# A change to a kernel

A Trainium2 kernel in raw Bass. Each change is traced through the code before it is run; then its result is given, and at the end why.

## The inputs

From the reference program:

~~~python
kernel_name = 'mk_adaln_ffn_d2_seqx_r8_b57a33'
~~~

The reference program's inputs, by name, type and shape:

~~~text
x: float32 [128, 32, 512]
cond_128: float32 [128, 128]
fside_S_0: float32 [32]
L0_cond_weight: float32 [32, 8, 9]
L0_cond_c_weight: float32 [32, 128]
L0_ffn_W_gate: float32 [512, 8]
L0_ffn_b_gate: float32 [8]
L0_ffn_W_e: float32 [8, 512, 512]
L0_ffn_b_e: float32 [8, 512]
L1_cond_W0: float32 [128, 128]
L1_cond_b0: float32 [128]
L1_cond_W1: float32 [128, 128]
L1_cond_b1: float32 [128]
L1_cond_W2: float32 [128, 8]
L1_cond_b2: float32 [8]
L1_cond_weight: float32 [8, 32, 32, 1]
L1_cond_bias_k: float32 [8, 32]
L1_ffn_qweight: int32 [64, 512]
L1_ffn_scales: float32 [512, 1]
L1_ffn_zeros: float32 [512, 1]
L1_ffn_bias: float32 [512]
~~~

## The kernel

This version passes the check below. Parts that the changes do not touch are left out, as marked.

~~~python
from contextlib import ExitStack
import numpy as np
import concourse.bass as bass
from concourse import mybir
F32 = mybir.dt.float32
BF16 = mybir.dt.bfloat16
F32R = mybir.dt.float32r
I32 = mybir.dt.int32
U32 = mybir.dt.uint32
ALU = mybir.AluOpType
ACT = mybir.ActivationFunctionType
AX = mybir.AxisListType
P = 128
N, C, L = 128, 32, 512
SUB = P // C
NG = N // SUB
TAPS, PAD, CG = 9, 4, 8
PH = L // P
B = 32
MH = P // B
SHIFTS = 3
KW = TAPS + 2 * (PH - 1)
E = 8
REGION = P + N * C
NT = (2 * N * C - E) // P + E
SURE = 2 * N * C // P
U = 4
XR = 4
RK = 2 * B
def live(i, n):
    return not isinstance(i, int) or 0 <= i < n
def wait(eng, sem, value):
    if not isinstance(value, int) or value > 0:
        eng.wait_ge(sem, value)
def stepped(eng, step, first, lo, hi, last):
    assert (hi - lo) % U == 0 and lo % U == 0
    for i in range(first, lo):
        step(i, i % U)
    with eng.Fori(0, (hi - lo) // U) as k:
        base = k * U + lo
        for j in range(U):
            step(base + j, j)
    for i in range(hi, last):
        step(i, i % U)
def ring_count(i, j, ring):
    return (i - j % ring) * (16 // ring) + 16
def build_program(nc, x, cond, fside, conv_w, ctx_w, w_gate, b_gate, w_e, b_e,
                  w0, b0, w1, b1, w2, b2, mix_w, mix_b, qweight, scales, zeros, bias, out):
    ctx = ExitStack()
    with ctx:
        def sb(name, shape, dt=F32):
            return ctx.enter_context(nc.sbuf_tensor(name, shape, dt))
        def sem(name):
            return ctx.enter_context(nc.semaphore(name))
        def dram(name, shape):
            return nc.dram_tensor(name, shape, F32, kind="Internal").ap()
# ... lines 57 to 62 left out
        out_g = out.rearrange("(g s) c l -> g (s c) l", s=SUB)
        we = sb("we", [P, E, PH, L])
        be_bc = sb("be_bc", [P, E, L])
        ctx_bc = sb("ctx_bc", [P, N * C])
        mixb_row = ctx_bc[0:2, :]
        mix_bd = sb("mix_bd", [P, NG, P])
        wq = sb("wq", [P, 4, L], F32R)
        scale_bc = sb("scale_bc", [P, L])
        zero_bc = sb("zero_bc", [P, L])
        bias_bc = sb("bias_bc", [P, L])
        xt = sb("xt", [P, XR, L])
        ring_a = sb("ring_a", [P, 2, L])
        phases = sb("phases", [P, 2, SUB, P + 2])
        hT = sb("hT", [P, 2, L])
        htok = sb("htok", [P, U, L])
        ring_b = sb("ring_b", [P, U, L])
        orow = sb("orow", [P, 2, L])
        ident = sb("ident", [P, P])
        before = sb("before", [P, P], BF16)
        ones = sb("ones", [P, P], BF16)
        wconv = sb("wconv", [P, SHIFTS, PH, C])
        wfull = sb("wfull", [C, C, KW])
        wg = sb("wg", [P, PH, P])
        bg_bc = sb("bg_bc", [P, E])
        iota_e = sb("iota_e", [P, E])
        region = sb("region", [P, E])
        lane = sb("lane", [P, 1])
        base = sb("base", [P, E])
        logit = sb("logit", [P, E])
        top = sb("top", [P, E])
        topi = sb("topi", [P, E], U32)
        chosen1 = sb("chosen1", [P, E])
        chosen = sb("chosen", [P, U, E], BF16)
        rank = sb("rank", [P, E])
        picked = sb("picked", [P, 2, E])
        expert_of = sb("expert_of", [P, NG, 2])
        row_of = sb("row_of", [P, NG, 2])
        row_i = sb("row_i", [P, U, 2], I32)
        tint = sb("tint", [P, E], I32)
        tshift = sb("tshift", [P, E], I32)
        prefix = sb("prefix", [P, 4, 2 * E])
        tstart = sb("tstart", [P, E])
        offs = sb("offs", [P, E])
        doffs = sb("doffs", [P, E])
        mask = sb("mask", [P, E])
        mprod = sb("mprod", [P, E])
        tsum = sb("tsum", [P, 4])
        used = sb("used", [P, 1])
# ... lines 111 to 140 left out
        mix_sb = sb("mix_sb", [N, C, C])
        wsel = htok[0:C, 1:4, :].rearrange("o a (b q i) -> o (a b) q i", q=PH, i=C)
        words = sb("words", [P, L], I32)
        y_t = we[:, 0, :, :]
        part = we[:, 1, :, :]
        found = we[:, 2:4, :, :].rearrange("p e q n -> p (e q) n").rearrange("p (g k) n -> p g k n", k=2)
        high = sb("high", [P, 2, L], F32R)
        low = sb("low", [P, 2, L], F32R)
        cls = sb("cls", [P, P])
        is_sum = sb("is_sum", [P, P])
        sel_b = sb("sel_b", [2, P])
        ones_r = sb("ones_r", [P, RK], F32R)
        cls_i = sb("cls_i", [P, 1], I32)
        cls_p = sb("cls_p", [P, 1])
        term = sb("term", [P, 3])
        ysum = sb("ysum", [P, 2])
        ysum_cols = sb("ysum_cols", [P, 2, P])
        terms_t = sb("terms_t", [RK, 2, P], F32R)
        terms_w = sb("terms_w", [RK, L], F32R)
        lane_i = sb("lane_i", [P, 1], I32)
        odd_i = sb("odd_i", [P, 1], I32)
        odd = sb("odd", [P, 1])
        even = sb("even", [P, 1])
        bank = [ctx.enter_context(nc.psum_tensor(f"bank{i}", [P, 512], F32)) for i in range(8)]
        ps_ph, ps_conv, ps_tok, ps_gate, ps_rank, ps_misc = (
            bank[1], bank[2:4], bank[4], bank[5], bank[6], bank[7])
        ps_exp = bank[2:4]
        ps_w = bank[4:7]
        ps_kernels = bank[0:2]
        ps_mix, ps_lin, ps_terms, ps_low = bank[4:6], bank[2:4], bank[6:8], bank[0:2]
        ident_ready = sem("ident_ready")
        pads_ready = sem("pads_ready")
        consts = sem("consts")
        mixbd_zero = sem("mixbd_zero")
        mixb_one = sem("mixb_one")
        wfull_zero = sem("wfull_zero")
        convw_in = sem("convw_in")
        cond_in = sem("cond_in")
        fs_in = sem("fs_in")
        gate_in = sem("gate_in")
        bg_in = sem("bg_in")
        mlp_in = sem("mlp_in")
        q_in = sem("q_in")
        be_in = sem("be_in")
        we_in = sem("we_in")
        x_in = [sem(f"x_in{i}") for i in range(XR)]
        dve_taps = sem("dve_taps")
        act_taps = sem("act_taps")
        wT_done = sem("wT_done")
        wconv_ready = sem("wconv_ready")
        condT_done = sem("condT_done")
        condT_ready = sem("condT_ready")
        ctx_mm = sem("ctx_mm")
        ctx_ready = sem("ctx_ready")
        ctx_out = sem("ctx_out")
        ctx_in = [sem(f"ctx_in{i}") for i in range(2)]
        deq = sem("deq")
        xT_ready = sem("xT_ready")
        ph_done = sem("ph_done")
        ph_ready = sem("ph_ready")
        conv_done = sem("conv_done")
        hT_ready = sem("hT_ready")
        gate_done = sem("gate_done")
        tok_done = sem("tok_done")
        tok_ready = sem("tok_ready")
        logit_ready = sem("logit_ready")
        top_ready = sem("top_ready")
        topi_ready = sem("topi_ready")
        expert_ready = sem("expert_ready")
        chosen1_ready = sem("chosen1_ready")
        chosen_ready = sem("chosen_ready")
        rank_done = sem("rank_done")
        rank_ready = sem("rank_ready")
        base_ready = sem("base_ready")
        row_ready = sem("row_ready")
        rowi_ready = sem("rowi_ready")
        scatter_go = sem("scatter_go")
        scattered = [sem(f"scattered{i}") for i in range(U)]
        table = sem("table")
        tab_done = sem("tab_done")
        tab_ready = sem("tab_ready")
# ... lines 222 to 235 left out
        gathered = [sem(f"gathered{i}") for i in range(U)]
        x3_in = [sem(f"x3_in{i}") for i in range(XR)]
        ya_ready = sem("ya_ready")
        y_ready = sem("y_ready")
        ysum_ready = sem("ysum_ready")
        mixed_done = sem("mixed_done")
        terms_done = sem("terms_done")
        high_ready = sem("high_ready")
        thigh_ready = sem("thigh_ready")
        low_ready = sem("low_ready")
        tlow_ready = sem("tlow_ready")
        lin_done = sem("lin_done")
        low_done = sem("low_done")
        colsum_done = sem("colsum_done")
        scaled_ready = sem("scaled_ready")
        part_ready = sem("part_ready")
        out_ready = sem("out_ready")
        out_out = [sem(f"out_out{i}") for i in range(2)]
        N_CONSTS = 12
        WARM_START, WARM, WARM_END = 8, 34, 42
        N_NIBBLES = 7 + 4 * 2
        N_DEQ = N_NIBBLES + 3 + 3 + 3 + 9
        CTX_FIRST = 2 * P
        zeros_t = orow[:, 0, :]
        lo1, hi1 = U, NG - 2 * U
        lo3, hi3 = U, NG - U
        lo2, hi2 = 2 * U, NT // U * U - 2 * U
        block = ctx.enter_context(nc.Block())
        def pick_taps(copy, phases_of, taps_ready):
            for t in range(SHIFTS):
                for p in phases_of:
                    k0 = PH * t - p + PH - 1
                    ins = copy(wsel[:, t * PH + p, :, :], wfull[:, :, k0:k0 + PH].rearrange("o i q -> o q i"))
                ins.then_inc(taps_ready, 1)
        @block.sync
        def _(sp):
            sp.dma_start(cond_sb[:, :], cond).then_inc(cond_in, 16)
            sp.dma_start(cw_sb[:, :], ctx_w).then_inc(cond_in, 16)
            sp.wait_ge(wfull_zero, 1)
            for s in range(C // CG):
                rows = slice(s * CG, (s + 1) * CG)
                sp.dma_start(wfull[rows, rows, PH - 1:PH - 1 + TAPS], conv_w[rows]).then_inc(convw_in, 16)
            for g in range(XR):
                sp.dma_start(xt[:, g, :], x_g[g]).then_inc(x_in[g], 16)
# ... lines 280 to 282 left out
            ctx_row = ctx_d.rearrange("(a n) c -> a (n c)", a=1)
            for i, cols in enumerate((slice(0, CTX_FIRST), slice(CTX_FIRST, N * C))):
                sp.dma_start(ctx_bc[:, cols], ctx_row[:, cols].to_broadcast((P, cols.stop - cols.start))).then_inc(ctx_in[i], 16)
            def load_we(e):
                return sp.dma_start(we[:, bass.ds(e, 1), :, :].rearrange("m a p n -> m (a p n)"),
                                    w_e[bass.ds(e, 1)].rearrange("a (m p) n -> m (a p n)", p=PH)).then_inc(we_in, 16)
            def zero_head(e):
                return sp.dma_start(lists_d[bass.ds(e * REGION, P), :], zeros_t).then_inc(head_out, 16)
            sp.wait_ge(consts, N_CONSTS)
            load_we(0)
            zero_head(0)
# ... lines 294 to 304 left out
            def list_step(s, j):
                a = s + 3
                if live(a, NT):
                    ja = (j + 3) % U
                    sp.reg_load(row_reg, tab[0:1, bass.ds(a, 1)])
                    row = sp.snap(row_reg, min_val=0, max_val=E * REGION - P)
                    wait(sp, lT_ready, a - 3)
                    for mh in range(MH):
                        sp.dma_start(htok[mh * B:(mh + 1) * B, ja, :].rearrange("r (h n) -> r h n", h=MH),
                                     lists_d[bass.ds(row, P), mh * P:(mh + 1) * P].rearrange("(h r) n -> r h n", r=B)
                                     ).then_inc(list_in[ja], 16)
            stepped(sp, list_step, -3, lo2, hi2 - U, NT - 3)
            def row_step(g, j):
                a = g + 6
                if live(a, NG):
                    ja = (j + 6) % U
                    wait(sp, ya_ready, a - 3)
                    sp.dma_start(xt[:, ja, :], x_g[bass.ds(a, 1)].rearrange("a p l -> p (a l)")).then_inc(x3_in[ja], 16)
                if live(g, NG):
                    wait(sp, out_ready, g + 1)
                    sp.dma_start(out_g[bass.ds(g, 1)].rearrange("a p l -> p (a l)"), orow[:, j % 2, :]).then_inc(out_out[j % 2], 16)
            stepped(sp, row_step, -6, lo3, hi3 - U, NG)
            for s in out_out:
                sp.wait_ge(s, 16 * (NG // 2))
        @block.gpsimd
        def _(pool):
            pool.memset(ident[:, :], 0.0).then_inc(ident_ready, 1)
            pool.wait_ge(ident_ready, 1)
            pool.affine_select(out=ident[:, :], in_=ident[:, :], compare_op=ALU.not_equal, fill=1.0, base=0,
                               pattern=[[-1, P]], channel_multiplier=1).then_inc(ident_ready, 1)
            for edge in (0, P + 1):
                pool.memset(phases[:, :, :, edge:edge + 1], 0.0).then_inc(pads_ready, 1)
            pool.memset(wg[:, :, :], 0.0).then_inc(consts, 1)
            pool.memset(before[:, :], 1.0).then_inc(consts, 1)
            pool.wait_ge(consts, 2)
            pool.dma_start(wg[:, :, 0:E], w_gate.rearrange("(m p) e -> m p e", p=PH)).then_inc(gate_in, 16)
            pool.affine_select(out=before[:, :], in_=before[:, :], compare_op=ALU.is_ge, fill=0.0, base=-1,
                               pattern=[[1, P]], channel_multiplier=-1).then_inc(consts, 1)
            pool.memset(ones[:, :], 1.0).then_inc(consts, 1)
            exact = dict(allow_small_or_imprecise_dtypes=True)
            pool.iota(iota_e[:, :], pattern=[[1, E]], base=0, channel_multiplier=0, **exact).then_inc(consts, 1)
            pool.iota(region[:, :], pattern=[[REGION, E]], base=P, channel_multiplier=0, **exact).then_inc(consts, 1)
            pool.iota(base[:, :], pattern=[[REGION, E]], base=P, channel_multiplier=0, **exact).then_inc(consts, 1)
            pool.iota(lane[:, :], pattern=[[0, 1]], base=0, channel_multiplier=1, **exact).then_inc(consts, 1)
            pool.iota(lane_i[:, :], pattern=[[0, 1]], base=0, channel_multiplier=1).then_inc(consts, 1)
            pool.iota(cls[:, :], pattern=[[0, P // B], [1, B // 2], [0, 2]], base=0, channel_multiplier=0, **exact).then_inc(consts, 1)
            pool.memset(prefix[:, :, :], 0.0).then_inc(consts, 1)
            pool.memset(zeros_t, 0.0).then_inc(consts, 1)
            for dst, src in ((w0_sb[:, :], w0), (w1_sb[:, :], w1), (w2_sb[:, :], w2),
                             (b0_sb[:, :], b0.rearrange("(n a) -> n a", a=1)),
                             (b1_sb[:, :], b1.rearrange("(n a) -> n a", a=1)),
                             (b2_bc[:, :], b2.rearrange("(a e) -> a e", a=1).to_broadcast((P, E))),
                             (mixw_sb, mix_w.rearrange("k o i a -> k (o i a)")),
# ... lines 358 to 360 left out
            def scatter_step(g, j):
                wait(pool, tok_ready, g + 1)
                wait(pool, rowi_ready, g + 1)
                pool.sem_inc(scatter_go, 1)
                for k in range(2):
                    pool.indirect_dma_start(lists_d, bass.IndirectOffsetOnAxis(ap=row_i[:, j, k:k + 1], axis=0),
                                            htok[:, j, :], None, bounds_check=E * REGION - 1,
                                            oob_is_err=False).then_inc(scattered[j], 16)
            stepped(pool, scatter_step, 0, lo1, hi1, NG)
# ... lines 370 to 372 left out
            def gather(g, j):
                wait(pool, gidx_ready, g + 1)
                wait(pool, y_ready, g - 3)
                pool.sem_inc(gather_go, 1)
                for k in range(2):
                    pool.indirect_dma_start(found[:, j, k, :], None, result_d,
                                            bass.IndirectOffsetOnAxis(ap=gidx[:, j, k:k + 1], axis=0),
                                            bounds_check=NT * P - 1, oob_is_err=False).then_inc(gathered[j], 16)
            def step3(g, j):
                if live(g + 4, NG):
                    gather(g + 4, (j + 4) % U)
                a = g - 1
                if live(a, NG):
                    ja = (j - 1) % U
                    wait(pool, part_ready, a + 1)
                    wait(pool, out_out[ja % 2], (a - ja % 2) * 8)
                    pool.tensor_tensor(orow[:, ja % 2, :], part[:, ja, :], y_t[:, ja, :], ALU.add).then_inc(out_ready, 1)
            stepped(pool, step3, -4, lo3, hi3 - U, NG + 1)
        @block.scalar
        def _(act):
            act.dma_start(fs_bc[:, :], fside.rearrange("(a c) -> a c", a=1).to_broadcast((P, C))).then_inc(fs_in, 16)
            act.wait_ge(ident_ready, 2)
            act.copy(g0[:, 0:1], ident[:, 0:1])
            act.wait_ge(convw_in, 16 * (C // CG))
            pick_taps(act.copy, range(PH // 2, PH), act_taps)
            def step1(g, j):
                a = g + 1
                if live(a, NG):
                    wait(act, ph_done, a + 1)
                    wait(act, conv_done, a - 1)
                    act.copy(phases[:, (j + 1) % 2, :, 1:P + 1].rearrange("k s (h l) -> k h s l", h=MH),
                             ps_ph[:, :].rearrange("k (h s l) -> k h s l", h=MH, s=SUB)).then_inc(ph_ready, 1)
                a = g - 1
                if live(a, NG):
                    ja = (j - 1) % U
                    wait(act, tok_done, a + 1)
                    wait(act, scattered[ja], (a - ja) * (32 // U))
                    act.copy(htok[:, ja, :].rearrange("t (h p l) -> t p h l", h=MH, p=PH),
                             ps_tok[:, :].rearrange("t (p h l) -> t p h l", p=PH, h=MH)).then_inc(tok_ready, 1)
                if isinstance(g, int) and g == -1:
                    act.dma_start(bg_bc[:, :], b_gate.rearrange("(a e) -> a e", a=1).to_broadcast((P, E))).then_inc(bg_in, 16)
                    for u in range(2):
                        act.dma_start(words[u:P:2, :], qweight).then_inc(q_in, 16)
                    act.dma_start(scale_bc[:, :], scales.rearrange("n a -> a n").to_broadcast((P, L))).then_inc(q_in, 16)
                    act.dma_start(zero_bc[:, :], zeros.rearrange("n a -> a n").to_broadcast((P, L))).then_inc(q_in, 16)
                    act.dma_start(bias_bc[:, :], bias.rearrange("(a n) -> a n", a=1).to_broadcast((P, L))).then_inc(q_in, 16)
                if isinstance(g, int) and g == lo1 - 1:
                    act.dma_start(be_bc[:, :, :].rearrange("p e n -> p (e n)"),
                                  b_e.rearrange("(a e) n -> a (e n)", a=1).to_broadcast((P, E * L))).then_inc(be_in, 16)
                if isinstance(g, int) and g >= hi1:
                    if g == hi1:
                        act.wait_ge(mlp_in, 16 * 8)
                        act.wait_ge(mlp_mm, 1)
                        act.activation(g0[:, :], ps_misc[:, 0:N], ACT.Gelu, bias=b0_sb[:, 0:1]).then_inc(mlp_ev, 1)
                    if g == hi1 + 1:
                        act.wait_ge(mlp_mm, 2)
                        act.activation(g1[:, :], ps_misc[:, 0:N], ACT.Gelu, bias=b1_sb[:, 0:1]).then_inc(mlp_ev, 1)
                    if g == hi1 + 3:
                        act.wait_ge(mlp_ev, 5)
                        act.activation(att_x[:, :], att[:, :], ACT.Exp, accum_out=att_s[:, 0:1]).then_inc(mlp_ev, 1)
# ... lines 433 to 438 left out
            def step2(s, j):
                a = s
                if live(a, NT):
                    wait(act, sum_ready, a + 1)
                    wait(act, result_out[j], (a - j) * (16 // U))
                    act.activation(ring_b[:, j, :], ring_a[:, j % 2, :], ACT.Relu, scale=0.5).then_inc(result_ready, 1)
                    wait(act, result_ready, a + 1)
                    act.dma_start(result_d[bass.ds(a * P, P), :], ring_b[:, j, :]).then_inc(result_out[j], 16)
# ... lines 447 to 456 left out
            def step3(g, j):
                if live(g, NG):
                    wait(act, terms_done, g + 1)
                    wait(act, low_done, g - 1)
                    act.copy(terms_t[:, j % 2, :], ps_terms[j % 2][0:RK, 0:P]).then_inc(thigh_ready, 1)
                a = g + 1
                if live(a, NG):
                    ja = (j + 1) % 2
                    wait(act, mixed_done, a + 1)
                    wait(act, lin_done, a - 1)
                    act.copy(high[:, ja, :], ps_mix[ja][:, :]).then_inc(high_ready, 1)
                a = g + 2
                if live(a, NG):
# ... lines 470 to 474 left out
                if live(a, NG):
                    ja = (j + 6) % U
                    wait(act, gathered[ja], (a - ja) * (32 // U))
                    act.copy(gidx[:, ja, :], place_i[:, bass.ds(a, 1), :].rearrange("p a k -> p (a k)")).then_inc(gidx_ready, 1)
            act.wait_ge(place_ready, 1)
            stepped(act, step3, -6, lo3, hi3 - U, NG)
        @block.vector
        def _(dve):
            def transpose_x(a, ja):
                wait(dve, x_in[ja], ring_count(a, ja, XR))
                wait(dve, ph_done, a - 1)
                dve.transpose(ring_a[:, ja % 2, :].rearrange("m (h q i) -> m q h i", h=MH, q=PH),
                              xt[:, ja, :].rearrange("c (h l q) -> c q h l", h=MH, q=PH)).then_inc(xT_ready, 1)
            dve.memset(wfull[:, :, :], 0.0).then_inc(wfull_zero, 1)
            dve.wait_ge(condT_done, 2)
            dve.tensor_copy(condT[:, :], ps_misc[:, 0:N]).then_inc(condT_ready, 1)
            dve.tensor_copy(cwT[:, :], ps_misc[:, N:N + C]).then_inc(condT_ready, 1)
            dve.wait_ge(ctx_mm, 1)
            dve.wait_ge(fs_in, 16)
            dve.tensor_tensor(ctx_sb[:, :], ps_misc[:, 0:C], fs_bc[:, :], ALU.add).then_inc(ctx_ready, 1)
            dve.wait_ge(convw_in, 16 * (C // CG))
            pick_taps(dve.tensor_copy, range(PH // 2), dve_taps)
# ... lines 497 to 500 left out
            deqs = [0]
            def deq_step(ins):
                deqs[0] += 1
                ins.then_inc(deq, 1)
                dve.wait_ge(deq, deqs[0])
            def odd_even():
                deq_step(dve.tensor_scalar(odd_i[:, :], lane_i[:, :], 1, None, ALU.bitwise_and))
                deq_step(dve.tensor_copy(odd[:, :], odd_i[:, :]))
                deq_step(dve.tensor_scalar(even[:, :], odd[:, :], -1.0, 1.0, ALU.mult, ALU.add))
            def pick_halves():
                half = orow[:, 1, :].bitcast(I32)
                odd_part = orow[:, 0, :]
                dve.wait_ge(q_in, 16 * 5)
                deq_step(dve.tensor_scalar(half, words[:, :], 16, None, ALU.logical_shift_right))
                deq_step(dve.tensor_scalar(odd_part, half, odd[:, 0:1], None, ALU.mult))
                deq_step(dve.tensor_scalar(half, words[:, :], 65535, None, ALU.bitwise_and))
                deq_step(dve.scalar_tensor_tensor(words[:, :], half, even[:, 0:1], odd_part, ALU.mult, ALU.add))
            def nibbles(first):
                nibble = orow[:, 1, :].bitcast(I32)
                for j in (first, first + 1):
                    deq_step(dve.tensor_scalar(nibble, words[:, :], 4 * j, 15, ALU.logical_shift_right, ALU.bitwise_and))
                    deq_step(dve.tensor_copy(wq[:, j, :], nibble))
            def rank_masks():
                deq_step(dve.tensor_scalar(is_sum[:, :], cls[:, :], 0.0, None, ALU.is_equal))
                deq_step(dve.tensor_scalar(sel_b[:, :], cls[0:2, :], lane[0:2, 0:1], 1.0, ALU.subtract, ALU.is_equal))
                deq_step(dve.tensor_scalar(ones_r[:, :], cls[:, 0:RK], 0.0, 1.0, ALU.mult, ALU.add))
                deq_step(dve.tensor_scalar(cls_i[:, :], lane_i[:, :], B - 1, None, ALU.bitwise_and))
                deq_step(dve.tensor_scalar(cls_i[:, :], cls_i[:, :], 1, None, ALU.logical_shift_right))
                deq_step(dve.tensor_copy(cls_p[:, :], cls_i[:, :]))
                deq_step(dve.tensor_scalar(term[:, 0:1], cls_p[:, :], 0.0, -1.0, ALU.is_equal, ALU.mult))
                for k in range(1, 3):
                    deq_step(dve.tensor_scalar(term[:, k:k + 1], cls_p[:, :], float(k), None, ALU.is_equal))
# ... lines 533 to 535 left out
            def rank_sums():
                dve.wait_ge(colsum_done, 1)
                deq_step(dve.tensor_tensor(full, ps_low[0][0:RK, :], scale_bc[0:RK, :], ALU.mult))
                deq_step(dve.scalar_tensor_tensor(full, zero_bc[0:RK, :], float(-L), full, ALU.mult, ALU.add))
                deq_step(dve.tensor_scalar(full, full, term[0:RK, 1:2], None, ALU.mult))
            def rank_rows():
                deq_step(dve.scalar_tensor_tensor(full, zero_bc[0:RK, :], term[0:RK, 0:1], full, ALU.mult, ALU.add))
                deq_step(dve.scalar_tensor_tensor(full, bias_bc[0:RK, :], term[0:RK, 2:3], full, ALU.mult, ALU.add))
                deq_step(dve.tensor_copy(full_high.bitcast(F32R), full))
            def rank_split():
                deq_step(dve.tensor_tensor(full_low, full, full_high, ALU.subtract))
                deq_step(dve.tensor_scalar(full, full_high, even[0:RK, 0:1], None, ALU.mult))
                deq_step(dve.scalar_tensor_tensor(terms_w[:, :], full_low, odd[0:RK, 0:1], full, ALU.mult, ALU.add))
            transpose_x(1, 1)
            dve.wait_ge(consts, N_CONSTS)
            dve.wait_ge(bg_in, 16)
            def mix_softmax(step):
                if step == 3:
                    dve.wait_ge(mlp_mm, 3)
                    dve.tensor_tensor(att_n[:, :], ps_misc[:, 0:E], b2_bc[:, :], ALU.add).then_inc(mlp_ev, 1)
                    dve.wait_ge(mlp_ev, 3)
                    dve.tensor_reduce(att_m[:, :], att_n[:, :], AX.X, ALU.max).then_inc(mlp_ev, 1)
                    dve.wait_ge(mlp_ev, 4)
                    dve.tensor_scalar(att[:, :], att_n[:, :], att_m[:, 0:1], None, ALU.subtract).then_inc(mlp_ev, 1)
# ... lines 560 to 564 left out
                if step == 5:
                    dve.wait_ge(mlp_mm, 4)
                    dve.tensor_copy(attT[:, :], ps_misc[0:E, 0:N]).then_inc(mlp_ev, 1)
            def step1(g, j):
                a, b = g - 1, g - 2
                ja, jb = (j - 1) % U, (j - 2) % U
                if isinstance(g, int) and g in (0, 2):
                    dve.wait_ge(ctx_in[g // 2], 16)
                if isinstance(g, int) and g >= hi1:
                    mix_softmax(g - hi1)
                if live(g, NG):
                    wait(dve, conv_done, g + 1)
                    wait(dve, tok_done, g - 1)
                    dve.tensor_tensor(hT[:, j % 2, :].rearrange("m (p s o) -> m s p o", p=PH, s=SUB),
                                      ps_conv[j % 2][:, :].rearrange("m (s p o) -> m s p o", s=SUB, p=PH),
                                      ctx_bc[:, bass.ds(g * P, P)].rearrange("m (s a o) -> m s a o", s=SUB, a=1).to_broadcast((P, SUB, PH, C)),
                                      ALU.add).then_inc(hT_ready, 1)
                if live(g + 2, NG):
                    transpose_x(g + 2, (j + 2) % U)
                if live(a, NG):
                    wait(dve, gate_done, a + 1)
                    dve.tensor_tensor(logit[:, :], ps_gate[:, 0:E], bg_bc[:, :], ALU.add).then_inc(logit_ready, 1)
                if live(b, NG):
                    wait(dve, rank_done, b + 1)
                    wait(dve, base_ready, b)
                    dve.tensor_tensor(rank[:, :], ps_rank[:, 0:E], base[:, :], ALU.add).then_inc(rank_ready, 1)
                if live(a, NG):
                    wait(dve, logit_ready, a + 1)
                if live(b, NG):
                    wait(dve, rank_ready, b + 1)
                    dve.tensor_tensor(base[:, :], base[:, :], ps_rank[:, E:2 * E], ALU.add).then_inc(base_ready, 1)
                if live(a, NG):
                    dve.max(top[:, :], logit[:, :]).then_inc(top_ready, 1)
                    wait(dve, top_ready, a + 1)
                if live(b, NG):
                    for k in range(2):
                        dve.scalar_tensor_tensor(picked[:, k, :], iota_e[:, :], expert_of[:, bass.ds(b, 1), k:k + 1].rearrange("p a k -> p (a k)"),
                                                 rank[:, :], ALU.is_equal, ALU.mult,
                                                 accum_out=row_of[:, bass.ds(b, 1), k:k + 1].rearrange("p a k -> p (a k)")).then_inc(row_ready, 1)
                if live(a, NG):
                    dve.max_index(topi[:, :], top[:, :], logit[:, :]).then_inc(topi_ready, 1)
                if live(b, NG):
                    wait(dve, row_ready, 2 * b + 2)
                    wait(dve, scattered[jb], (b - jb) * (32 // U))
                    dve.tensor_scalar(row_i[:, jb, :], row_of[:, bass.ds(b, 1), :].rearrange("p a k -> p (a k)"), 0.0, None, ALU.add).then_inc(rowi_ready, 1)
                if live(a, NG):
                    wait(dve, topi_ready, a + 1)
                    dve.tensor_scalar(expert_of[:, bass.ds(a, 1), :].rearrange("p a k -> p (a k)"), topi[:, 0:2], 0.0, None, ALU.add).then_inc(expert_ready, 1)
                    wait(dve, expert_ready, a + 1)
                    e1, e2 = (expert_of[:, bass.ds(a, 1), k:k + 1].rearrange("p a k -> p (a k)") for k in range(2))
                    dve.tensor_scalar(chosen1[:, :], iota_e[:, :], e1, None, ALU.is_equal).then_inc(chosen1_ready, 1)
                    wait(dve, chosen1_ready, a + 1)
                    wait(dve, rank_done, a - 3)
                    dve.scalar_tensor_tensor(chosen[:, ja, :], iota_e[:, :], e2, chosen1[:, :], ALU.is_equal, ALU.add).then_inc(chosen_ready, 1)
            stepped(dve, step1, 0, lo1, hi1, NG + 2)
            n = [0]
            def then(*stage):
                for ins in stage:
                    ins.then_inc(table, 1)
                n[0] += len(stage)
                dve.wait_ge(table, n[0])
            dve.wait_ge(base_ready, NG)
            then(dve.scalar_tensor_tensor(tint[:, :], base[:, :], float(P - 1), region[:, :], ALU.add, ALU.subtract))
            then(dve.tensor_scalar(tshift[:, :], tint[:, :], 7, None, ALU.logical_shift_right))
            then(dve.tensor_copy(prefix[:, 0, E:], tshift[:, :]))
            for k in range(3):
                then(dve.tensor_tensor(prefix[:, k + 1, E:], prefix[:, k, E:], prefix[:, k, E - (1 << k):2 * E - (1 << k)], ALU.add))
            then(dve.tensor_tensor(tstart[:, :], prefix[:, 3, E:], prefix[:, 0, E:], ALU.subtract),
                 dve.scalar_tensor_tensor(offs[:, :], prefix[:, 3, E:], float(-P), base[:, :], ALU.mult, ALU.add),
# ... lines 634 to 645 left out
            dve.wait_ge(tab_done, 1)
            dve.tensor_copy(tab[:, :], ps_misc[0:3, 256:256 + P]).then_inc(tab_ready, 1)
            for k in range(2):
                dve.wait_ge(mlp_mm, 5 + k)
                src = ps_kernels[k][:, :].rearrange("n (o i) -> n i o", i=C)
                ins = dve.tensor_copy(mix_sb[:, :, k * 16:k * 16 + 16], src)
                if k == 0:
                    ins.then_inc(mlp_ev, 1)
                    dve.wait_ge(mlp_mm, 7)
                    dve.tensor_copy(mixb_sb[:, :], ps_misc[:, 0:C])
                else:
                    ins.then_inc(mlp_ev, 1)
            def find_places(first, last):
                rows2 = row_of[:, :, :].rearrange("p g k -> p (g k)")
                expert2 = expert_of[:, :, :].rearrange("p g k -> p (g k)")
                for e in range(first, last):
                    if e == 0:
                        then(dve.tensor_scalar(shift_s[:, :], expert2, 0.0, offs[:, 0:1], ALU.is_equal, ALU.mult))
                    else:
                        then(dve.tensor_scalar(shift_e[:, :], expert2, float(e), offs[:, e:e + 1], ALU.is_equal, ALU.mult))
                        then(dve.tensor_tensor(shift_s[:, :], shift_s[:, :], shift_e[:, :], ALU.add))
                if last == E:
                    dve.tensor_tensor(place_i[:, :, :].rearrange("p g k -> p (g k)"), rows2, shift_s[:, :], ALU.subtract).then_inc(place_ready, 1)
# ... lines 669 to 671 left out
            def step2(s, j):
                a = s + 1
                if live(a, NT):
# ... lines 675 to 677 left out
                    dve.transpose(hT[:, ja % 2, :].rearrange("m (p h r) -> m h p r", p=PH, h=MH),
                                  htok[:, ja, :].rearrange("r (h p l) -> r h p l", h=MH, p=PH)).then_inc(lT_ready, 1)
                if isinstance(s, int) and s in side_work:
                    side_work[s]()
                if live(s, NT):
# ... lines 683 to 685 left out
                    dve.tensor_tensor(ring_a[:, j % 2, :], ps_exp[j % 2][:, :],
                                      be_bc[:, bass.ds(expert, 1), :].rearrange("p a n -> p (a n)"), ALU.add).then_inc(sum_ready, 1)
            side_work = {1: rank_masks, 2: odd_even, 3: pick_halves, 4: lambda: nibbles(0), 5: lambda: nibbles(2),
                         7: rank_sums, hi2: rank_rows, hi2 + 1: rank_split, hi2 + 2: lambda: find_places(0, 3),
# ... lines 690 to 693 left out
            def step3(g, j):
# ... lines 695 to 700 left out
                if live(a, NG):
                    wait(dve, x3_in[ja], ring_count(a, ja, XR))
                    wait(dve, gathered[ja], (a - ja) * (32 // U) + 32)
                    wait(dve, out_ready, a - 3)
                    dve.tensor_tensor(y_t[:, ja, :], xt[:, ja, :], found[:, ja, 0, :], ALU.add).then_inc(ya_ready, 1)
                if live(c, NG):
                    wait(dve, scaled_ready, c + 1)
                    wait(dve, low_done, c + 1)
                    dve.tensor_tensor(part[:, jc, :], part[:, jc, :], ps_low[jc % 2][:, :], ALU.add).then_inc(part_ready, 1)
                if live(g, NG):
                    wait(dve, thigh_ready, g + 1)
# ... lines 712 to 724 left out
        def _(pe):
            def warm_up(times):
                for _ in range(times):
                    pe.transpose(bank[0][:, 0:P], ident[:, :], ident[:, :])
            def transpose_phases(a, ja):
                wait(pe, xT_ready, a + 1)
                wait(pe, ph_ready, a)
                for h in range(MH):
                    mm = pe.transpose(ps_ph[:, h * P:(h + 1) * P], ring_a[:, ja % 2, h * P:(h + 1) * P], ident[:, :])
                mm.then_inc(ph_done, 1)
            pe.wait_ge(ident_ready, 2)
            pe.wait_ge(cond_in, 32)
            pe.transpose(ps_misc[:, 0:N], cond_sb[:, :], ident[:, :]).then_inc(condT_done, 1)
            pe.transpose(ps_misc[:, N:N + C], cw_sb[:, :], ident[0:C, 0:C]).then_inc(condT_done, 1)
            pe.wait_ge(condT_ready, 2)
            pe.matmul(ps_misc[:, 0:C], condT[:, :], cwT[:, :], start=True, stop=True).then_inc(ctx_mm, 1)
            warm_up(WARM_START)
            for t in range(SHIFTS):
                pe.wait_ge(dve_taps, t + 1)
                pe.wait_ge(act_taps, t + 1)
                for p in range(PH):
                    mm = pe.transpose(ps_w[t][:, p * C:(p + 1) * C],
                                      wsel[:, t * PH + p, :, :].rearrange("o q i -> o (q i)"), ident[0:C, 0:C])
                mm.then_inc(wT_done, 1)
            transpose_phases(0, 0)
            warm_up(WARM_START)
            def mix_layers(step):
                if step == 0:
                    pe.wait_ge(mlp_in, 16 * 8)
                    pe.matmul(ps_misc[:, 0:N], w0_sb[:, :], condT[:, :], start=True, stop=True).then_inc(mlp_mm, 1)
                if step == 1:
                    pe.wait_ge(mlp_ev, 1)
                    pe.matmul(ps_misc[:, 0:N], w1_sb[:, :], g0[:, :], start=True, stop=True).then_inc(mlp_mm, 1)
                if step == 2:
                    pe.wait_ge(mlp_ev, 2)
                    pe.matmul(ps_misc[:, 0:E], g1[:, :], w2_sb[:, :], start=True, stop=True).then_inc(mlp_mm, 1)
                if step == 4:
                    pe.wait_ge(mlp_ev, 8)
                    pe.transpose(ps_misc[0:E, 0:N], att_n[:, :], ident[:, :]).then_inc(mlp_mm, 1)
                if step == NG + 1 - hi1:
                    pe.wait_ge(mlp_ev, 9)
                    for k in range(2):
                        pe.matmul(ps_kernels[k][:, :], attT[:, :], mixw_sb[:, k * 512:(k + 1) * 512], start=True, stop=True).then_inc(mlp_mm, 1)
                    pe.matmul(ps_misc[:, 0:C], attT[:, :], mixb_w[:, :], start=True, stop=True).then_inc(mlp_mm, 1)
            def count_ranks(a, ja):
                wait(pe, chosen_ready, a + 1)
                wait(pe, base_ready, a)
                pe.matmul(ps_rank[:, 0:E], before[:, :], chosen[:, ja, :], start=True, stop=True)
                pe.matmul(ps_rank[:, E:2 * E], ones[:, :], chosen[:, ja, :], start=True, stop=True).then_inc(rank_done, 1)
            def gate_and_rows(a, ja):
                wait(pe, hT_ready, a + 1)
                wait(pe, logit_ready, a)
                if isinstance(a, int) and a == 0:
                    pe.wait_ge(gate_in, 16)
                    pe.wait_ge(consts, N_CONSTS)
                for p in range(PH):
                    mm = pe.matmul(ps_gate[:, 0:P], hT[:, ja % 2, p * P:(p + 1) * P], wg[:, p, :],
                                   start=(p == 0), stop=(p == PH - 1))
                mm.then_inc(gate_done, 1)
                wait(pe, tok_ready, a)
                for p in range(PH):
                    mm = pe.transpose(ps_tok[:, p * P:(p + 1) * P], hT[:, ja % 2, p * P:(p + 1) * P], ident[:, :])
                mm.then_inc(tok_done, 1)
            def step1(g, j):
                if live(g, NG):
                    wait(pe, ph_ready, g + 1)
                    wait(pe, hT_ready, g - 1)
                    if isinstance(g, int) and g == 0:
                        pe.wait_ge(wconv_ready, SHIFTS)
                    for s in range(SUB):
                        for t in range(SHIFTS):
                            mm = pe.matmul(ps_conv[j % 2][:, s * P:(s + 1) * P], phases[:, j % 2, s, t:t + P],
                                           wconv[:, t, :, :].rearrange("k p o -> k (p o)"),
                                           start=(t == 0), stop=(t == SHIFTS - 1))
                    mm.then_inc(conv_done, 1)
                if live(g + 1, NG):
                    transpose_phases(g + 1, j + 1)
                for_rank = (count_ranks, g - 2, (j - 2) % U)
                for_gate = (gate_and_rows, g - 1, (j - 1) % U)
                last = isinstance(g, int) and g == NG
                for part, a, ja in (for_gate, for_rank) if last else (for_rank, for_gate):
                    if live(a, NG):
                        part(a, ja)
                if isinstance(g, int) and g >= hi1:
                    mix_layers(g - hi1)
            stepped(pe, step1, 0, lo1, hi1, NG + 2)
            pe.wait_ge(tab_ready, 1)
            pe.transpose(ps_misc[0:3, 256:256 + P], tab_f[:, :], ident[:, :]).then_inc(tab_done, 1)
            for _ in range(WARM):
                pe.transpose(bank[6][:, 0:P], ident[:, :], ident[:, :])
            pe.wait_ge(tab_ready, 2)
            pe.wait_ge(we_in, 16 * E)
            def product(s, j):
                expert = pe.value_load(tab[1:2, bass.ds(s, 1)], min_val=0, max_val=E - 1)
                wait(pe, lT_ready, s + 1)
                wait(pe, sum_ready, s - 1)
                for p in range(PH):
                    mm = pe.matmul(ps_exp[j % 2][:, :], hT[:, j % 2, p * P:(p + 1) * P],
                                   we[:, bass.ds(expert, 1), p, :].rearrange("m a n -> m (a n)"),
                                   start=(p == 0), stop=(p == PH - 1))
                mm.then_inc(exp_done, 1)
            def step2(s, j):
                if isinstance(s, int) and s >= SURE:
# ... lines 828 to 836 left out
                if isinstance(s, int) and s == 6:
                    pe.wait_ge(deq, N_NIBBLES + 9)
                    for q in range(4):
                        mm = pe.matmul(ps_low[0][0:RK, :], ones_r[:, :], wq[:, q, :], start=(q == 0), stop=(q == 3))
                    mm.then_inc(colsum_done, 1)
            stepped(pe, step2, 0, lo2, hi2, NT)
            pe.wait_ge(mix_in, 16 * (1 + SUB))
# ... lines 844 to 846 left out
            def step3(g, j):
                a = g + 1
                if live(a, NG):
# ... lines 850 to 852 left out
                    for q in range(4):
                        mm = pe.matmul(ps_mix[ja % 2][:, q * P:(q + 1) * P], y_t[:, ja, q:L:4],
                                       mix_bd[:, bass.ds(a, 1), :].rearrange("c a t -> c (a t)"), start=True, stop=True)
                    mm.then_inc(mixed_done, 1)
                if live(g, NG):
                    wait(pe, low_ready, g + 1)
                    wait(pe, scaled_ready, g - 1)
                    for h, half in enumerate((high, low)):
                        for q in range(4):
                            mm = pe.matmul(ps_lin[j % 2][:, :], half[:, j % 2, q * P:(q + 1) * P], wq[:, q, :],
                                           start=(h == q == 0), stop=(h == 1 and q == 3))
                    mm.then_inc(lin_done, 1)
                if live(a, NG):
                    wait(pe, ysum_ready, a + 1)
                    wait(pe, tlow_ready, a - 1)
                    terms = ps_terms[ja % 2][:, 0:P]
                    pe.matmul(terms, ysum_cols[:, ja % 2, :], mix_bd[:, bass.ds(a, 1), :].rearrange("c a t -> c (a t)"), start=True, stop=False)
                    pe.matmul(terms, sel_b[:, :], mixb_row[:, bass.ds(a * P, P)], start=False, stop=True).then_inc(terms_done, 1)
                if live(g, NG):
                    wait(pe, tlow_ready, g + 1)
                    wait(pe, part_ready, g - 1)
                    pe.matmul(ps_low[j % 2][:, :], terms_t[:, j % 2, :], terms_w[:, :], start=True, stop=True).then_inc(low_done, 1)
            stepped(pe, step3, -1, lo3, hi3, NG)
_INS = ['x', 'cond_128', 'fside_S_0', 'L0_cond_weight', 'L0_cond_c_weight', 'L0_ffn_W_gate', 'L0_ffn_b_gate',
# ... lines 877 to 879 left out
def kernel(**inputs):
# ... lines 881 to 884 left out
    for name in _INS:
        a = np.ascontiguousarray(inputs[name])
        arrays[f"in_{name}"] = a
        args.append(nc.dram_tensor(f"in_{name}", a.shape, mybir.dt.from_np(a.dtype), kind="ExternalInput").ap())
    result = nc.dram_tensor("out", (N, C, L), F32, kind="ExternalOutput").ap()
# ... lines 890 to 893 left out
~~~

## The check

Each version is built for the chip and then run in the instruction-level simulator with its race detector on. The run must end, and the outputs must be finite and agree with the reference within bounds. A version can fail by a data race, a semaphore race, a deadlock, NaN or inf, wrong values, a read of memory that it has not written, or a refusal by the build. The simulator fills memory that was never written with NaN and refuses most reads of bytes that still belong to an earlier tile.

## Change 1, to the kernel above

~~~diff
--- before.py
+++ after.py
@@ -82,13 +82,14 @@
         ones = sb("ones", [P, P], BF16)
         wconv = sb("wconv", [P, SHIFTS, PH, C])
         wfull = sb("wfull", [C, C, KW])
-        wg = sb("wg", [P, PH, P])
+        wg = sb("wg", [P, PH, E + P])
         bg_bc = sb("bg_bc", [P, E])
         iota_e = sb("iota_e", [P, E])
         region = sb("region", [P, E])
         lane = sb("lane", [P, 1])
         base = sb("base", [P, E])
         logit = sb("logit", [P, E])
+        partial = sb("partial", [P, E])
         top = sb("top", [P, E])
         topi = sb("topi", [P, E], U32)
         chosen1 = sb("chosen1", [P, E])
@@ -161,9 +162,11 @@
         odd_i = sb("odd_i", [P, 1], I32)
         odd = sb("odd", [P, 1])
         even = sb("even", [P, 1])
-        bank = [ctx.enter_context(nc.psum_tensor(f"bank{i}", [P, 512], F32)) for i in range(8)]
-        ps_ph, ps_conv, ps_tok, ps_gate, ps_rank, ps_misc = (
-            bank[1], bank[2:4], bank[4], bank[5], bank[6], bank[7])
+        bank = [ctx.enter_context(nc.psum_tensor(f"bank{i}", [P, 512], F32)) for i in range(4)]
+        ps_both = ctx.enter_context(nc.psum_tensor("bank45", [P, 2, 512], F32))
+        bank += [ps_both[:, 0, :], ps_both[:, 1, :]]
+        bank += [ctx.enter_context(nc.psum_tensor(f"bank{i}", [P, 512], F32)) for i in (6, 7)]
+        ps_ph, ps_conv, ps_rank, ps_misc = bank[1], bank[2:4], bank[6], bank[7]
         ps_exp = bank[2:4]
         ps_w = bank[4:7]
         ps_kernels = bank[0:2]
@@ -178,6 +181,8 @@
         cond_in = sem("cond_in")
         fs_in = sem("fs_in")
         gate_in = sem("gate_in")
+        gate_ident = sem("gate_ident")
+        partial_ready = sem("partial_ready")
         bg_in = sem("bg_in")
         mlp_in = sem("mlp_in")
         q_in = sem("q_in")
@@ -200,7 +205,6 @@
         ph_ready = sem("ph_ready")
         conv_done = sem("conv_done")
         hT_ready = sem("hT_ready")
-        gate_done = sem("gate_done")
         tok_done = sem("tok_done")
         tok_ready = sem("tok_ready")
         logit_ready = sem("logit_ready")
@@ -251,7 +255,7 @@
         part_ready = sem("part_ready")
         out_ready = sem("out_ready")
         out_out = [sem(f"out_out{i}") for i in range(2)]
-        N_CONSTS = 12
+        N_CONSTS = 11
         WARM_START, WARM, WARM_END = 8, 34, 42
         N_NIBBLES = 7 + 4 * 2
         N_DEQ = N_NIBBLES + 3 + 3 + 3 + 9
@@ -332,11 +336,13 @@
             pool.wait_ge(ident_ready, 1)
             pool.affine_select(out=ident[:, :], in_=ident[:, :], compare_op=ALU.not_equal, fill=1.0, base=0,
                                pattern=[[-1, P]], channel_multiplier=1).then_inc(ident_ready, 1)
+            pool.wait_ge(ident_ready, 2)
             for edge in (0, P + 1):
                 pool.memset(phases[:, :, :, edge:edge + 1], 0.0).then_inc(pads_ready, 1)
-            pool.memset(wg[:, :, :], 0.0).then_inc(consts, 1)
+            for p in range(PH):
+                pool.tensor_copy(wg[:, p, E:], ident[:, :]).then_inc(gate_ident, 1)
             pool.memset(before[:, :], 1.0).then_inc(consts, 1)
-            pool.wait_ge(consts, 2)
+            pool.wait_ge(consts, 1)
             pool.dma_start(wg[:, :, 0:E], w_gate.rearrange("(m p) e -> m p e", p=PH)).then_inc(gate_in, 16)
             pool.affine_select(out=before[:, :], in_=before[:, :], compare_op=ALU.is_ge, fill=0.0, base=-1,
                                pattern=[[1, P]], channel_multiplier=-1).then_inc(consts, 1)
@@ -407,8 +413,11 @@
                     ja = (j - 1) % U
                     wait(act, tok_done, a + 1)
                     wait(act, scattered[ja], (a - ja) * (32 // U))
-                    act.copy(htok[:, ja, :].rearrange("t (h p l) -> t p h l", h=MH, p=PH),
-                             ps_tok[:, :].rearrange("t (p h l) -> t p h l", p=PH, h=MH)).then_inc(tok_ready, 1)
+                    rows = htok[:, ja, :].rearrange("t (h b q l) -> t b q h l", h=MH, b=2, q=2)
+                    for b in range(2):
+                        ins = act.copy(rows[:, b, :, :, :],
+                                       ps_both[:, b, 0:2 * (E + P)].rearrange("t (q n) -> t q n", q=2)[:, :, E:].rearrange("t q (h l) -> t q h l", h=MH))
+                    ins.then_inc(tok_ready, 1)
                 if isinstance(g, int) and g == -1:
                     act.dma_start(bg_bc[:, :], b_gate.rearrange("(a e) -> a e", a=1).to_broadcast((P, E))).then_inc(bg_in, 16)
                     for u in range(2):
@@ -582,12 +591,16 @@
                 if live(g + 2, NG):
                     transpose_x(g + 2, (j + 2) % U)
                 if live(a, NG):
-                    wait(dve, gate_done, a + 1)
-                    dve.tensor_tensor(logit[:, :], ps_gate[:, 0:E], bg_bc[:, :], ALU.add).then_inc(logit_ready, 1)
+                    wait(dve, tok_done, a + 1)
+                    dve.tensor_reduce(partial[:, :], ps_both[:, :, 0:2 * (E + P)].rearrange("t b (q n) -> t b q n", q=2)[:, :, :, 0:E].rearrange("t b q e -> t e b q"),
+                                      AX.XY, ALU.add).then_inc(partial_ready, 1)
                 if live(b, NG):
                     wait(dve, rank_done, b + 1)
                     wait(dve, base_ready, b)
                     dve.tensor_tensor(rank[:, :], ps_rank[:, 0:E], base[:, :], ALU.add).then_inc(rank_ready, 1)
+                if live(a, NG):
+                    wait(dve, partial_ready, a + 1)
+                    dve.tensor_tensor(logit[:, :], partial[:, :], bg_bc[:, :], ALU.add).then_inc(logit_ready, 1)
                 if live(a, NG):
                     wait(dve, logit_ready, a + 1)
                 if live(b, NG):
@@ -773,17 +786,15 @@
                 pe.matmul(ps_rank[:, E:2 * E], ones[:, :], chosen[:, ja, :], start=True, stop=True).then_inc(rank_done, 1)
             def gate_and_rows(a, ja):
                 wait(pe, hT_ready, a + 1)
-                wait(pe, logit_ready, a)
+                wait(pe, partial_ready, a)
+                wait(pe, tok_ready, a)
                 if isinstance(a, int) and a == 0:
                     pe.wait_ge(gate_in, 16)
+                    pe.wait_ge(gate_ident, PH)
                     pe.wait_ge(consts, N_CONSTS)
                 for p in range(PH):
-                    mm = pe.matmul(ps_gate[:, 0:P], hT[:, ja % 2, p * P:(p + 1) * P], wg[:, p, :],
-                                   start=(p == 0), stop=(p == PH - 1))
-                mm.then_inc(gate_done, 1)
-                wait(pe, tok_ready, a)
-                for p in range(PH):
-                    mm = pe.transpose(ps_tok[:, p * P:(p + 1) * P], hT[:, ja % 2, p * P:(p + 1) * P], ident[:, :])
+                    cols = slice(p % 2 * (E + P), (p % 2 + 1) * (E + P))
+                    mm = pe.matmul(ps_both[:, p // 2, cols], hT[:, ja % 2, p * P:(p + 1) * P], wg[:, p, :], start=True, stop=True)
                 mm.then_inc(tok_done, 1)
             def step1(g, j):
                 if live(g, NG):
~~~

### Trace

1. The hunks in order.
- `wg` grows from `[P, PH, P]` to `[P, PH, E + P]` (2048 to 2176 bytes per partition), and `partial` `[P, E]` is new (32 bytes).
- PSUM becomes `bank0..3`, then `bank45` as `[P, 2, 512]`, then banks 6 and 7. `bank[4]` and `bank[5]` are now views of `ps_both`; `ps_tok` and `ps_gate` go.
- Semaphores `gate_ident` and `partial_ready` are added, and `gate_done` is removed.
- `N_CONSTS` goes from 12 to 11.
- Pool waits for `ident_ready` 2, makes four identity copies into `wg[:, p, E:]`, and drops the `wg` memset. Its wait on `consts` goes from 2 to 1.
- ACT reads `ps_both` in two copies per group.
- DVE reduces `ps_both` into `partial`, then adds the bias into `logit`.
- PE does four 136-column matmuls in place of four gate matmuls and four transposes.

2. Space and PSUM layout. SBUF grows by 160 bytes per partition. The full sum cannot be formed because buffers in lines 111 to 140 are left out. PSUM holds 4 + 2 + 2 = 8 banks of 2 KiB, as before. `ps_w = bank[4:7]` becomes two views plus one tensor, and each use slices with two indices, as in `ps_w[t][:, p * C:(p + 1) * C]`, which a 2-D view accepts. `ps_mix = bank[4:6]` is likewise sliced `[:, :]` and `[:, q * P:...]`. The names `bank6` and `bank7` are unique.

3. Is the `consts` count right? Pool increments are: `before` memset 1, its affine_select 2, `ones` 3, `iota_e` 4, `region` 5, `base` 6, `lane` 7, `lane_i` 8, `cls` 9, `prefix` 10, zeros 11. That equals `N_CONSTS = 11`. `pool.wait_ge(consts, 1)` follows exactly one issued increment, the memset that the select rewrites, so no other increment can meet it.

4. Who writes `wg` before PE reads it? The DMA writes columns 0:8 (`gate_in` 16) and Pool copies write 8:136 for p = 0..3 (`gate_ident` 4). The byte ranges are disjoint, so losing the order between memset and DMA costs nothing. PE waits at a = 0 for `gate_in` 16, `gate_ident` PH and `consts` 11. The copies read `ident` after `pool.wait_ge(ident_ready, 2)`. Every column is written and covered.

5. The matmul. For p = 0..3 the output is `ps_both[:, p // 2, cols]`, with cols 0:136 or 136:272 in bank 4 (p = 0, 1) or bank 5 (p = 2, 3). Each fits in 512 columns of one bank. Output column e is hT_p.T @ w_gate_p; column 8 + l is hT_p transposed through the identity. Every matmul has `start=True, stop=True`. The PSUM page of the Trainium skill says `first_mm` clears bits over the whole bank and not data, and nothing accumulates here, so p = 1 does not hurt the result of p = 0.

6. ACT's addresses. Previously destination p, h, l sat at h*128 + p*32 + l. Now `(h b q l)` with b = 2, q = 2 gives h*128 + b*64 + q*32 + l, where p = 2b + q. The source is columns 8:136 of block q in bank b, split as h = 4, l = 32, matching the old `(p h l)` source. Each copy has partition plus q, h, l. The increment hangs on the second copy only. ScalarE is a strict FIFO, and the same engine ends `pick_taps` with one increment on the last of several copies. Both halves are announced.

7. DVE's reduction. The view `t e b q` is `[128, 8, 2, 2]` with steps 1, 512, 136; `AX.XY` folds b and q, leaving `[128, 8]`. That sums the four K slices the old PSUM chain accumulated. There is one PSUM input, fp32, and the advanced page of the skill allows one instruction to read several PSUM banks. Only the rounding order changes.

8. Same-engine order on DVE. `partial` is written, then `wait(dve, partial_ready, a + 1)` precedes its read into `logit`, and `logit_ready` a + 1 is waited before `dve.max`. The next trip's overwrite of `partial` comes after that wait, so its reader has completed. The previous readers of `logit` are covered by `topi_ready` a + 1 in the earlier trip.

9. PE overwriting `ps_both`. For a = 1 it waits `partial_ready` 1 and `tok_ready` 1, so both readers of a = 0 are finished. For a = 31 both waits are 31. For a = 0 banks 4 and 5 last held weight transposes; PE has waited `wconv_ready` SHIFTS at g = 0, before `gate_and_rows(0)` at g = 1. The code that increments `wconv_ready` is left out. `hT` slot reuse is held by `tok_done` g - 1, which is now the last PE read of that tile.

10. Can the merged wait deadlock? Take g = 10. PE's `gate_and_rows(9)` needs `hT_ready` 10 (DVE trip 9), `partial_ready` 9 (DVE trip 9, tile 8) and `tok_ready` 9 (ACT trip 9). ACT trip 9 needs `ph_done` 11, made in PE trip 9, and `tok_done` 9, also PE trip 9. Its `scattered[0]` target of 64 for tile 8 covers tiles 0 and 4, whose rows were made in DVE trips up to 6. DVE trip 9 needs `conv_done` 10, `ph_done` 10, `tok_done` 9 and `rank_done` 8, all made by PE trip 9 at the latest. No wait points ahead. At g = 32 PE runs the gate for tile 31 first, then ranks for tile 30; DVE trip 32 waits `tok_done` 32, which that call gives. No cycle forms.

11. Do ACT and DVE meet in one bank? For tile a both wait for `tok_done` a + 1. ACT then reads columns 8:136 and 144:272 of banks 4 and 5, while DVE reads columns 0:8 and 136:144 of the same banks. No semaphore orders the two reads. Before, ACT read bank 4 and DVE read bank 5. The PSUM page says two engines on one bank and quadrant at once collide on silicon, reads against reads included. That is a real hardware hazard. As memory accesses, though, they are two reads of disjoint bytes with no write, so neither can change the other's value in an ordinary race model. Whether the simulator's bank check counts two reads is not shown. The question stays open as the principal risk.

12. PE writes against those reads, the case where data would be lost, are ordered by both waits in step 9. Step 3 of the kernel reuses banks 4 and 5 through `ps_mix` long after the last gate read. Removing `gate_done` leaves no printed user, nor do `ps_gate` and `ps_tok`; left-out lines cannot be inspected for them.

13. Weighing. Counts, coverage, layout, values and progress all hold on the printed lines. The riskiest new access is the `tensor_reduce` over `ps_both` beside ACT's copies: `wait(pe, partial_ready, a)` with `wait(pe, tok_ready, a)` closes the write side, while the read-read bank overlap remains unordered. If the check flags reads against reads, the failure is a bank conflict at the first tile. Otherwise the version should agree with the reference. The forecast leans to a pass, with that reservation.

Verdict before the run: it passes the check (chance of passing: 66 in 100).

### Result

The version failed with a data race.

~~~text
PsumBankConflict: PSUM bank conflict (core 0): Activation READ(bank45) and the earlier DVE READ(bank45) both use PSUM bank 4, partitions 0-31, and nothing orders them: the earlier instruction is DVE instruction #20 and engine Activation is only synchronized with DVE instructions through #17.
Prior Instruction I-1966 : DVE TensorReduce wait:S[tok_done]>=1 out=[dt.float32@partial_set:[[8, 128], [1, 8]]] in=[dt.float32@bank45_set:[[1024, 128], [1, 8], [512, 2], [136, 2]]] op=AluOpType.add axis=AxisListType.XY  update:S[partial_ready]++1
Current Instruction I-1400 : ACT TensorCopy wait:S[tok_done]>=1 out=[dt.float32@htok_set:[[2048, 128], [32, 2], [128, 4], [1, 32]]] in=[dt.float32@bank45_set+8:[[1024, 128], [136, 2], [1, 128]]] 
  Fil
~~~

## Trying a fix

Step 11 found this. DVE instruction #20, the TensorReduce behind `tok_done` 1, and the Activation TensorCopy share PSUM bank 4; Activation knows DVE only through #17. A repair can order the two readers; `partial_ready`, already raised by the reduction, can hold both ACT copies.

~~~diff
--- before.py
+++ after.py
@@ -414,4 +414,5 @@
                     wait(act, tok_done, a + 1)
                     wait(act, scattered[ja], (a - ja) * (32 // U))
+                    wait(act, partial_ready, a + 1)
                     rows = htok[:, ja, :].rearrange("t (h b q l) -> t b q h l", h=MH, b=2, q=2)
                     for b in range(2):
~~~

ACT reads tile a only after DVE's reduction of it, in both banks; the reduction of a + 1 follows `tok_done` a + 2, which PE raises after `tok_ready` a + 1. The next `partial_ready` increment is thus ordered after ACT's wait. DVE needs only earlier ACT trips before reducing, so no printed cycle forms. The left-out softmax lines and the rounding of the identity products remain the risk, a modest one. Chance of passing: 85 in 100.

The patched version passed the check.

The run confirms that one wait on `partial_ready` orders both ACT copies behind DVE's reduction, and that the left-out softmax lines caused no deadlock; the patched version was not run on a chip. The patch cures the fault and keeps the 136-column matmuls and their packing into two banks. It gives up the overlap of ACT's copies with the reduction of the same tile. A wait of DVE on `tok_ready` a + 1 before the reduction would order the two readers the other way round; that version was not run.

## Why change 1 failed

The deciding rule is in the PSUM page of the Trainium skill: different engines may not use one bank and quadrant at once, reads against reads and disjoint columns included. The check applies the same rule. Before the change, separate banks protected these lines: ACT read `ps_tok` in bank 4 and DVE read `ps_gate` in bank 5.

On a chip. By that page, an overlap raises `PSUM_COLLISION` and colliding readers mostly get wrong data. Whether these two reads would overlap on a chip was not run.

The trace in hindsight. Step 11 stated that no semaphore orders the two reads and cited the page that includes reads against reads. It then argued that two reads of disjoint bytes are harmless "in an ordinary race model" and left the question open, and step 13 carried that into a forecast of a pass. The assumption that the check might ignore bank use by two readers had no support. The check's list of failure kinds names a data race without naming bank conflicts, but the page's rule has no exception for reads. The two identical `tok_done` waits were enough to decide.

Step 9 is right that both readers finish before PE's next write, but that orders PE against each reader, not the readers against each other. The patched version supplies that order with a wait between the readers.

To carry over. When a change lets two engines use the same 32-partition quadrant of one PSUM bank, look for waits that order the two accesses against each other, even if both only read and their columns are disjoint. One semaphore that releases both does not order them.
